# A change to a kernel

A Trainium2 kernel in raw Bass for eight cores. Each change is traced through the code before it is run; then its result is given, and at the end why.

## The inputs

The reference program's inputs, by name, type and shape, before any split over the cores:

~~~text
L0_attn_hidden_states: float32 [4, 512, 512]
L0_attn_Wq: float32 [512, 512]
L0_attn_Wkv: float32 [512, 32]
L0_attn_Wo: float32 [512, 512]
L0_ffn_route_w: float32 [8, 512]
L0_ffn_A: float32 [8, 16, 512]
L0_ffn_Bw: float32 [8, 512, 16]
L1_attn_w_qkv: float32 [1536, 512]
L1_attn_b_qkv: float32 [1536]
L1_attn_w_out: float32 [512, 512]
L1_attn_b_out: float32 [512]
L1_ffn_W_base: float32 [512, 512]
L1_ffn_b_base: float32 [512]
L1_ffn_lora_A: float32 [16, 8, 512]
L1_ffn_lora_B: float32 [16, 512, 8]
L1_ffn_router_W: float32 [16, 512]
L1_ffn_router_b: float32 [16]
L1_ffn_domain_prior: float32 [16]
L1_ffn_active: int32 [4]
~~~

## The kernel

This version passes the check below. Parts that the changes do not touch are left out, as marked.

~~~python
from contextlib import ExitStack
import numpy as np
import concourse.bass as bass
from concourse import mybir
F32 = mybir.dt.float32
F32R = mybir.dt.float32r
BF16 = mybir.dt.bfloat16
I32 = mybir.dt.int32
ALU = mybir.AluOpType
ACT = mybir.ActivationFunctionType
AX = mybir.AxisListType
CORES = 8
P = 128
BATCH, SEQ, D = 4, 512, 512
SHARERS = CORES // BATCH
KC = D // P
QT = SEQ // P
OWN = P // SHARERS
OWN_SEQ = SEQ // SHARERS
OT = OWN_SEQ // P
HEADS, HD = 32, 16
# ... lines 22 to 29 left out
UH = 4
UNITS = HEADS // UH
CH = P // HD
CHUNKS = HEADS // CH
STACKS = 5
PARTS = 3
# ... lines 36 to 38 left out
USED = MAX0 + PARTS
V0 = 64
KV_COLS = V0 + HD
GATED = E0 * R0 + E0
PICKED = Z1 + A1
# ... lines 44 to 55 left out
    at = {g: iter(steps) for g in "AB"}
# ... lines 57 to 63 left out
class Attention:
    def __init__(self, tag, own_k, width, groups, half, pieces, done_with, first, alone, buffers, views=None):
        self.first, self.alone, self.buffers = first, alone, buffers
        self.tag, self.own_k, self.width, self.half = tag, own_k, width, half
        self.queries = width * QT
        self.rows = self.queries // P
# ... lines 70 to 80 left out
        self.at = {item: i for i, item in enumerate(order)}
        self.max_at = {item: i for i, item in enumerate(x for x in order if x[0] == "A")}
    def keys(self, g):
        qt = self.groups[g][0]
        return (qt + 1) * P * (QT // self.rows)
ATT0 = Attention(
    "m_", False, P,
    [(0, (0, 1, 2, 3)), (1, (0, 1)), (1, (2, 3))] + [(qt, (j,)) for qt in (2, 3) for j in range(UH)], 5,
    [(0, (0, 1)), (0, (2, 3)), (1, (1, 2)), (1, (3,)), (2, (2, 3)), (3, (3,))], (2, 4, 5, 6), 4, 3, 3)
ATT1 = Attention(
    "h_", True, OWN,
    [(0, (0, 1)), (0, (2, 3))] + [(1, (j,)) for j in range(UH)], 4,
    [(kt, (0, 1, 2, 3)) for kt in range(QT)],
    (1, 2, 3, 4), 6, 4, 2, (2, 2, 4, 4))
def macaron(nc, w, out):
# ... lines 96 to 108 left out
    with ctx:
        x = sb("x", [P, QT, D])
        act_high, act_low = split("act", [P, KC, SEQ])
        ident, identb = sb("ident", [P, P]), sb("identb", [P, P], BF16)
# ... lines 113 to 120 left out
        w_b1 = sb("w_b1", [Z1 + 1, D])
        gate_b = sb("gate_b", [P, A1])
        b_qk1 = sb("b_qk1", [P, 2 * CHUNKS])
        b_o1 = sb("b_o1", [P, D])
        b_v1 = sb("b_v1", [P, CHUNKS])
        sums = sb("sums", [P, 2, SEQ // HD])
        neg_max = sb("neg_max", [P, QT, UH])
        nm_parts = sb("nm_parts", [P, PARTS * UH * QT], BF16)
        nm_rest = sb("nm_rest", [P, QT, UH])
        nm_rows = sb("nm_rows", [PARTS * UH * QT, P], BF16)
        key_parts = sb("key_parts", [1, 3, SEQ], BF16)
        slope, slope_rest = sb("slope", [HEADS, 2, HD]), sb("slope_rest", [HEADS, 1])
        slope_parts = sb("slope_parts", [HEADS, PARTS], BF16)
        rest = sb("rest", [P, SEQ])
        number8 = sb("number8", [P, E0])
        mx, pick = sb("mx", [P, QT]), sb("pick", [P, QT])
        hit, gate = sb("hit", [P, QT, E0]), sb("gate", [P, QT, E0])
# ... lines 138 to 140 left out
        def shared(first, then):
            made = []
            sizes = [sum((2 if t == BF16 else 4) * int(np.prod(s[1:])) for _, s, t in each) for each in (first, then)]
            with ExitStack() as c:
                made.append([sb(n, s, t, c) for n, s, t in first])
            with ExitStack() as c:
                made.append([sb(n, s, t, c) for n, s, t in then])
            sb(first[0][0] + "_place", [P, max(sizes) // 4])
            return made
        def pair(name, shape):
            return [(name + "_high", shape, F32R), (name + "_low", shape, F32R)]
        full = [P, KC, D]
        (w_ar0, w_b0), (x_own,) = shared([("w_ar0", [P, KC, GATED], F32), ("w_b0", [P, D], F32)],
# ... lines 154 to 160 stand in the diff
        (key_rows, v_first, vv0, k_parts0, slope_rows), (vv1,) = shared(
            [("key_rows", [4, SEQ], F32), ("v_first", [KV_COLS, SEQ], F32), ("vv0", [P, QT, HD, 2], F32),
             ("k_parts0", [HD, TERMS, SEQ], BF16), ("slope_rows", [HEADS, TERMS, SEQ], BF16)],
            [("vv1", [P, QT, HEADS, HD, 2], F32)])
        (q0, kv0, o0), kv1 = shared([("w_q0", full, F32), ("w_kv0", [P, KC, KV_COLS], F32), ("w_o0", full, F32)],
                                    pair("w_v1", full) + pair("w_k1", full))
        w_v1, w_k1 = kv1[0:2], kv1[2:4]
        half_w = [P, KC, D // 2]
        first, then = shared(
            pair("w_q0", full) + pair("w_kv0", [P, KC, KV_COLS])
            + [("Qs0", [USED, STACKS, UH, SEQ], BF16)] + pair("w_o0", full)
            + [("staged", half_w, F32)] + pair("cut", half_w),
            pair("w_base", full) + [("gap", [P, D + P], F32)]
            + [("Qs1", [USED, STACKS, UH, OWN_SEQ], BF16), ("Ks1", [USED, STACKS, UH, SEQ], BF16)] + pair("w_q1", full))
# ... lines 175 to 183 left out
        (lora_a, lora_b), (o_raw,) = shared([("lora_a", [P, D], F32), ("lora_b", [P, D], F32)], [("o_raw", [P, 2, SEQ], F32)])
        (rout,), (wzT,) = shared([("rout", [E1, D], F32)], [("wzT", [Z1 + 1, QT, P], F32)])
# ... lines 186 to 188 left out
        Y = [ps(f"Y{t}", [P, 512]) for t in range(QT)]
        pS = [ps(f"S{i}", [P, 2, 512]) for i in range(2)]
        Z = [pS[t // 2][:, t % 2, :] for t in range(QT)]
        turning, pO = Y[0:3], Y[3]
        slope_dram = dram("slope_terms", (TERMS, HEADS, SEQ), BF16)
        inv_dram = {"m_": dram("inv0", (CHUNKS, CH, SEQ)), "h_": dram("inv1", (CHUNKS, CH, OWN_SEQ))}
        cut_dram = {n: dram(n + "_cut", (2, P, KC, D)) for n in ("w_q1", "w_o1")}
# ... lines 196 to 207 left out
        ln_names = "s_ln xhat xt_ready xt_high "
        F = {"a_": sems("ab_", ln_names + "up_done s_gate wh_done wt_ready wt_done y_ready x_done"),
             "c_": sems("cd_", ln_names + "xt_low z_ready s_gate s_mix lg_done ex_done wz_done wt_ready wt_done y_ready x_done"),
             "p_": sems("pq_", ln_names + "xt_low v_ready v_done")}
        F.update({"b_": F["a_"], "d_": F["c_"], "q_": F["p_"]})
        def nth(tag, t):
            return t + 1 + (QT if tag in ("b_", "d_", "q_") else 0)
# ... lines 215 to 221 stand in the diff
            AT[at.tag] = s
        HEAD0 = [("Q", 0), ("K", 0)] + [("Q", c) for c in range(1, CHUNKS)]
        HEAD1 = [(kind, c) for c in range(CHUNKS) for kind in "KQ"]
        BANKS0 = [Z[0], Z[3], Z[1], Z[2], Y[3]]
        BANKS1 = [Z[0], Z[2], Z[1], Z[3], Y[3], Z[2], Z[3], Y[3]]
        BANK_BEFORE1 = {5: 1, 6: 3, 7: 4}
        START = steps_of("a_", FFN0) + steps_of("p_", ("ln", "T"))
# ... lines 229 to 233 left out
        def tile_of(t):
            return slice(t * P, (t + 1) * P)
        def x_of(tag):
            return x_own if tag == "d_" else x
        def head_items(at):
            return HEAD1 if at.own_k else HEAD0
        def head_bank(at, i):
            return (BANKS1 if at.own_k else BANKS0)[i]
        Q_TERMS, K_TERMS = ((0, 3, 5), (1, 4), (2,)), ((0, 1, 2), (3, 4), (5,))
        def term_slots(at, kind, c):
            if not at.own_k and kind == "K":
                return k_parts0
            parts = q_parts0 if not at.own_k else q_parts1 if kind == "Q" else k_parts1
            return parts[:, TERMS * (c % at.buffers):TERMS * (c % at.buffers + 1)]
        def term(at, kind, c, i):
            return term_slots(at, kind, c)[:, i, 0:at.queries if kind == "Q" else SEQ]
# ... lines 250 to 252 left out
        def scores_view(at, i):
            kt, members = at.pieces[i]
            buf, wide = pS[i % 2], at.queries - kt * at.width
            if not at.own_k:
# ... lines 257 to 261 left out
        def probs_of(at, kt, members):
            if not at.own_k:
                return probs[kt % 2][:, (members[0] - kt) * UH * P:(members[-1] + 1 - kt) * UH * P].rearrange("p (b w) -> p b w", w=UH * P)
            wide = at.queries - kt * at.width
            view = probs[kt % 2][:, 0:UH * wide].rearrange("p (j w) -> p j w", w=wide)
            each = at.views[kt]
            return view if each == len(members) else view.rearrange("p (i j) w -> p i j w", j=each)
        def probs_for(at, kt, j):
            wide = at.queries - kt * at.width
            if at.own_k:
                return probs[kt % 2][:, j * wide:(j + 1) * wide]
            return probs[kt % 2][:, 0:UH * wide].rearrange("p (b j w) -> p b j w", j=UH, w=P)[:, :, j, :]
# ... lines 274 to 279 left out
        def stack_loaded(eng, at, n):
            eng.wait_ge(AT[at.tag]["slopes_in"], 16)
            eng.wait_ge(AT[at.tag]["loaded"][n % STACKS], (UH + n // STACKS * (UH + 1)) * 16)
            if at.own_k:
                eng.wait_ge(AT[at.tag]["keys_loaded"][n % STACKS], (n // STACKS + 1) * UH * 16)
# ... lines 285 to 290 left out
        def load_heads(eng, at, n, kind, stack, out_sem):
            for j in range(UH):
                slots = term_slots(at, kind, n // 2)
                eng.dma_start(stack[0:SLOPE0, n % STACKS, j, :], slots[(n % 2) * UH + j::CH]).then_inc(out_sem, 16)
        def queries(at, n):
            return (Qs1 if at.own_k else Qs0)[:, n % STACKS]
        def keys(at, n, j, rows, cols):
            return Ks1[0:rows, n % STACKS, j, cols] if at.own_k else k_all[0:rows, cols]
        with nc.Block() as block:
            @block.tensor
            def _(pe):
                def products(dst, factors, start=True, stop=True):
                    for i, (a, b) in enumerate(factors):
                        last = pe.matmul(dst, a, b, start=start and i == 0, stop=stop and i == len(factors) - 1)
                    return last
# ... lines 306 to 311 left out
                def act_cols(cols):
                    return lambda k: (act_high[:, k, cols], act_low[:, k, cols])
                def keep_busy(count):
                    for _ in range(count):
                        pe.matmul(Z[3].rearrange("p (k q) -> p k q", q=P), identb[:],
                                  identb[:].unsqueeze(1).broadcast_to([P, 512 // P, P]), start=True, stop=True)
                def turn_rows(tag, t):
                    s = F[tag]
                    keep_busy(BUSY.get((tag, "T", t), 0))
                    pe.wait_ge(s["xhat"], nth(tag, t))
                    for k in range(KC):
                        last = pe.transpose(Y[t][:, k * P:(k + 1) * P], xhat[:, t, k * P:(k + 1) * P], ident[:])
                    last.then_inc(s["xt_ready"], 1)
                def up(tag, t):
# ... lines 326 to 329 left out
                    products(Y[t][:, 0:GATED], [(xT[:, k, tile_of(t)], w_ar0[:, k, :]) for k in range(KC)]
                             ).then_inc(s["up_done"], 1)
                def turn_gated(tag, t):
                    s = F[tag]
                    pe.wait_ge(s["wh_done"], nth(tag, t))
                    pe.transpose(Y[t][:, 0:P], wh[:, t, :], ident[:]).then_inc(s["wt_ready"], 1)
# ... lines 336 to 352 left out
                def turn_mixed(tag, t):
                    s = F[tag]
                    pe.wait_ge(s["wz_done"], nth(tag, t))
                    pe.transpose(Z[t][0:Z1, 0:P], wz[:, t, :], ident[:]).then_inc(s["wt_ready"], 1)
# ... lines 357 to 360 left out
                def values_of_tile(tag, t):
# ... lines 362 to 366 left out
                    products(Y[t][:], thrice(act_cols(tile_of(t)), lambda k: (w_v1[0][:, k, :], w_v1[1][:, k, :]))
                             ).then_inc(s["v_ready"], 1)
                def output(at, t, chunks):
                    s, weights = AT[at.tag], w_o1 if at.own_k else w_o0
                    pe.wait_ge(s["norm_done"], chunks[-1] + 1 + (t if chunks[-1] == CHUNKS - 1 else 0))
                    if chunks[0] == 0:
                        if t == QT - 1:
                            pe.wait_ge(s["o_done"], UNITS)
                        if t == 0:
                            for item in at.items[-TURNS:]:
                                item_read(pe, at, item)
                            if at.own_k:
                                pe.wait_ge(cut_in["w_o1"], 2 * KC * 16)
                            else:
                                pe.wait_ge(high0, 3)
                                pe.wait_ge(low0, 2 + CHUNKS)
                    last = products(Y[t][:], thrice(act_cols(tile_of(t)), lambda k: (weights[0][:, k, :], weights[1][:, k, :]), chunks),
                                    start=chunks[0] == 0, stop=chunks[-1] == CHUNKS - 1)
                    if chunks[-1] == CHUNKS - 1:
                        last.then_inc(s["out_done"], 1)
                run = {"T": turn_rows, "up": up, "down": down, "z": low_rank, "base": base, "experts": experts, "V": values_of_tile}
                def step(tag, name, tiles):
                    for t in tiles:
                        if name == "turn":
                            (turn_gated if tag in ("a_", "b_") else turn_mixed)(tag, t)
                        elif name == "out":
                            output(ATT0 if tag == "m_" else ATT1, t, range(CHUNKS - 1, CHUNKS))
                        elif name in run:
                            run[name](tag, t)
                def project(at, i, kind, c, tokens=slice(0, SEQ)):
                    s = AT[at.tag]
                    cols = slice(c * P, (c + 1) * P)
                    if not at.own_k:
                        weights = w_kv0 if kind == "K" else w_q0
                        cols = slice(0, KV_COLS) if kind == "K" else cols
                    else:
                        weights = w_k1 if kind == "K" else w_q1
                    if at.own_k and kind == "Q":
                        moving = lambda k: tuple(a[:, k, :].rearrange("p (t q) -> p t q", q=P)[:, :, 0:OWN] for a in (act_high, act_low))
                        tokens = slice(0, at.queries)
                    else:
                        moving = lambda k: (act_high[:, k, tokens], act_low[:, k, tokens])
                    if at.own_k and i in BANK_BEFORE1:
                        pe.wait_ge(s["rest_done"], BANK_BEFORE1[i] + 1)
                    last = products(head_bank(at, i)[0:cols.stop - cols.start, tokens],
                                    thrice(lambda k: (weights[0][:, k, cols], weights[1][:, k, cols]), moving))
                    if tokens.stop == (at.queries if kind == "Q" else SEQ):
                        last.then_inc(s["proj"], 1)
                def max_scores(at, n, lo, hi):
                    s = AT[at.tag]
                    for g in range(lo, hi):
# ... lines 418 to 423 left out
                        wide, mask = at.keys(g), causal_own if at.own_k else causal
                        masked = SHARERS * P if at.own_k else P
                        view = turning[at.at[item] % 3][:, 0:len(heads) * wide].rearrange("p (h k) -> p h k", k=wide)
                        for i, j in enumerate(heads):
                            pe.matmul(view[:, i, :], queries(at, n)[0:MAX0, j, tile_of(qt)],
                                      keys(at, n, j, MAX0, slice(0, wide)), start=i == 0, stop=False)
                        pe.matmul(view[:, :, wide - masked:wide], identb[:],
                                  mask[:].unsqueeze(1).broadcast_to([P, len(heads), masked]),
                                  start=False, stop=True).then_inc(s["ready"], 1)
                def max_rows(at, n):
# ... lines 434 to 436 left out
                    rows = PARTS * UH * at.rows
                    pe.matmul(turning[at.at[item] % TURNS][0:rows, 0:P], nm_parts[:, 0:rows], identb[:], start=True, stop=True
                              ).then_inc(s["ready"], 1)
                def scores(at, n, i):
# ... lines 441 to 446 left out
                    if at.own_k:
                        each, wide = at.views[kt], at.queries - kt * at.width
                        for a in range(0, len(members), each):
                            bank = pS[i % 2][:, a // each, 0:each * wide].rearrange("p (j w) -> p j w", w=wide)
                            for b in range(each):
                                j = members[a + b]
                                pe.matmul(bank[:, b, :], keys(at, n, j, USED, tile_of(kt)), queries(at, n)[:, j, kt * at.width:at.queries],
                                          start=b == 0, stop=False)
                            last = pe.matmul(bank[:, :, 0:at.width], identb[:],
                                             causal_t[:, 0:at.width].unsqueeze(1).broadcast_to([P, each, at.width]),
                                             start=False, stop=True)
                    else:
                        for b, qt in enumerate(members):
                            bank = pS[i % 2][:, b, :].rearrange("p (j w) -> p j w", w=P)
                            last = pe.matmul(bank, keys(at, n, 0, USED, tile_of(kt)), queries(at, n)[:, :, tile_of(qt)],
                                             start=True, stop=qt != kt)
                            if qt == kt:
                                last = pe.matmul(bank, identb[:], causal_t[:].unsqueeze(1).broadcast_to([P, UH, P]), start=False, stop=True)
                    last.then_inc(s["s_ready"], 1)
                def values(at, n, kt):
# ... lines 467 to 470 left out
                    if kt == 0 and n == 0:
                        pe.wait_ge(s["rest_done"], len(head_items(at)))
                    for j in range(UH):
                        v = (vv1[:, kt, n * UH + j] if at.own_k else vv0[:, kt]).rearrange("p d s -> p (d s)")
                        last = pe.matmul(pO[32 * j:32 * (j + 1), kt * at.width:at.queries], v, probs_for(at, kt, j),
                                         start=kt == 0, stop=kt == QT - 1)
                    last.then_inc(s["pv_done"], 1)
# ... lines 478 to 487 stand in the diff
                    max_scores(at, 1, 0, at.half)
                    for n in range(UNITS):
                        ahead, after = n + 1 < UNITS, n + 2 < UNITS
                        two = NP - QT
                        scores(at, n, 0)
                        if n == 0:
                            pe.wait_ge(s["rest_done"], len(head_items(at)) - 1)
                            if not at.own_k:
                                pe.wait_ge(s["v_read"], 1)
# ... lines 497 to 524 left out
                            max_scores(at, n + 2, 2, at.half)
                        if not ahead:
                            for t in range(2, at.rows - 1):
                                output(at, t, range(EARLY))
                        values(at, n, 3)
                    pe.wait_ge(s["exp_done"], UNITS * NP)
                    gather(at, UNITS - 2)
                    for t in range(at.rows):
# ... lines 533 to 538 stand in the diff
                        pe.matmul(Y[0][:, k * PICKED:k * PICKED + Z1], lora_a[:, k * P:(k + 1) * P],
                                  sel_er[:].rearrange("p a r -> p (a r)"), start=k == 0, stop=True, skip_group_check=True)
                        last = pe.matmul(Y[0][:, k * PICKED + Z1:(k + 1) * PICKED], rout[:, k * P:(k + 1) * P], sel_e16[:],
                                         start=False, stop=True, skip_group_check=True)
                    last.then_inc(picked, 1)
                    pe.matmul(Y[1][0:Z1, :], sel_er[:].rearrange("p a r -> p (a r)"), lora_b[:], start=True, stop=True).then_inc(picked, 1)
                    pe.matmul(Y[2][:, 0:A1], bias_bc[:], sel_e16[:], start=True, stop=True).then_inc(picked, 1)
                def project_group(tiles):
# ... lines 547 to 564 left out
                pe.wait_ge(low0, 1 + CHUNKS)
# ... lines 566 to 568 left out
                pe.wait_ge(s["v_in"], 1)
                for t in range(QT):
                    last = pe.transpose(Z[3][:, t * HD:(t + 1) * HD],
                                        v_first[V0:KV_COLS, tile_of(t)], ident[V0:KV_COLS, V0:KV_COLS])
                last.then_inc(s["v_ready"], 1)
                pe.wait_ge(s["kv_in"], 16)
# ... lines 575 to 594 left out
                for i, (kind, c) in enumerate(HEAD1):
# ... lines 596 to 603 left out
                    project(ATT1, i, kind, c, slice(first_half.stop, SEQ) if i in EARLY_KEYS else slice(0, SEQ))
# ... lines 605 to 608 left out
            def _(act):
                def take_rows(tag, t):
                    s = F[tag]
                    act.wait_ge(s["xt_ready"], nth(tag, t))
                    act.copy((xT if tag in ("a_", "b_") else act_high)[:, :, tile_of(t)],
                             Y[t][:].rearrange("p (k q) -> p k q", k=KC)).then_inc(s["xt_high"], 1)
                def take_turned(tag, t):
                    s = F[tag]
                    act.wait_ge(s["wt_ready"], nth(tag, t))
                    if tag in ("a_", "b_"):
                        act.copy(whT[:, t, :], Y[t][:, 0:P]).then_inc(s["wt_done"], 1)
                    else:
                        act.copy(wzT[0:Z1, t, :], Z[t][0:Z1, 0:P]).then_inc(s["wt_done"], 1)
                def take_values(tag, t):
                    s = F[tag]
                    act.wait_ge(s["v_ready"], t + 1)
                    act.copy(vv1[:, t, :, :, 0], Y[t][:].rearrange("p (h d) -> p h d", h=HEADS)).then_inc(s["v_done"], 1)
# ... lines 626 to 635 left out
                def high(at, i):
                    s, (kind, c) = AT[at.tag], head_items(at)[i]
                    rows, wide = slice(0, HD if kind == "K" and not at.own_k else P), at.queries if kind == "Q" else SEQ
                    act.wait_ge(s["proj"], i + 1)
                    if c >= at.buffers:
                        for n in (2 * (c - at.buffers), 2 * (c - at.buffers) + 1):
                            if kind == "Q":
                                act.wait_ge(s["loaded"][n], UH * 16)
                            else:
                                act.wait_ge(s["keys_loaded"][n], UH * 16)
                    dst, src = term(at, kind, c, (Q_TERMS if kind == "Q" else K_TERMS)[0][0]), head_bank(at, i)[rows, 0:wide]
                    if at.own_k:
                        col = c + (CHUNKS if kind == "K" else 0)
                        act.activation(dst, src, ACT.Identity, bias=b_qk1[:, col:col + 1]).then_inc(s["hi_done"], 1)
                    else:
                        act.copy(dst, src).then_inc(s["hi_done"], 1)
                def high_again(at, i):
# ... lines 653 to 655 left out
                    act.copy(again(at, kind, c), h.unsqueeze(1).broadcast_to([h.shape[0], 2, h.shape[1]]))
                def middle(at, i):
# ... lines 658 to 660 left out
                    act.copy(m, rest[0:m.shape[0], 0:m.shape[1]]).then_inc(s["mid_done"], 1)
                def middle_again(at, i):
# ... lines 663 to 665 left out
                    act.copy(term(at, kind, c, two), term(at, kind, c, one)).then_inc(s["again_done"], 1)
                def take_picked():
                    act.wait_ge(picked, 1)
                    act.copy(w_z1[0][:].rearrange("p k m -> p (k m)"), Y[0][:, 0:KC * PICKED]).then_inc(pick_read, 1)
                    act.wait_ge(picked, 2)
                    act.copy(w_b1[0:Z1, :], Y[1][0:Z1, :]).then_inc(pick_read, 1)
                    act.wait_ge(picked, 3)
                    act.copy(gate_b[:], Y[2][:, 0:A1]).then_inc(pick_read, 1)
                def copy_max(at, n):
# ... lines 675 to 678 left out
                    rows = PARTS * UH * at.rows
                    act.copy(nm_rows[0:rows, :], turning[at.at[("M", n)] % TURNS][0:rows, 0:P]).then_inc(s["rows_out"], 1)
# ... lines 681 to 687 left out
                def units(at):
                    s, NP = AT[at.tag], len(at.pieces)
                    for n in range(UNITS):
                        for i in range(NP - 2):
                            exps(at, n, i)
                        if n + 1 < UNITS:
                            copy_max(at, n + 1)
                        exps(at, n, NP - 2)
                        exps(at, n, NP - 1)
                        if n >= 2:
# ... lines 698 to 703 stand in the diff
                        for i, (m, (h, _)) in enumerate(((kv0, w_kv0), (q0, w_q0))):
                            act.wait_ge(got_raw0[i], 16)
                            act.copy(h[:], m[:]).then_inc(high0, 1)
                    if tag == "select":
                        act.wait_ge(s_pick, 1)
                        act.activation(lprior[:], prior[:], ACT.Ln).then_inc(prior_log, 1)
                s = AT["m_"]
# ... lines 711 to 717 left out
                act.copy(v_first[V0:KV_COLS, :], head_bank(ATT0, 1)[V0:KV_COLS, :]).then_inc(s["v_in"], 1)
# ... lines 719 to 748 left out
            def _(dve):
                V_SCALE = (1024.0 / 27.0) ** 2
                LN = 9
                def norm(tag, tiles):
                    s, G = F[tag], len(tiles)
                    base = (nth(tag, tiles[0]) - 1) * LN
                    def each(i, op):
                        for j, t in enumerate(tiles):
# ... lines 757 to 759 left out
                    def statistics(t, v, y, a):
                        if tag == "a_":
                            dve.wait_ge(got_x[t], 16)
                        elif tag in ("b_", "d_"):
                            dve.wait_ge(AT["m_" if tag == "b_" else "h_"]["x_done"], t + 1)
                        else:
                            before = {"p_": "a_", "c_": "b_", "q_": "c_"}[tag]
                            dve.wait_ge(F[before]["x_done"], nth(before, t))
# ... lines 768 to 770 left out
                    each(2, lambda t, v, y, a: dve.tensor_scalar(v, mean_var[:, t, 1:2], EPS, V_SCALE, ALU.add, ALU.mult))
                    each(3, lambda t, v, y, a: dve.tensor_scalar(y.bitcast(I32), v.bitcast(I32), -0.5, RSQRT_MAGIC + SIGN_BIT,
                                                                 ALU.mult, ALU.add))
                    each(4, lambda t, v, y, a: dve.scalar_tensor_tensor(a, y, v, y, ALU.mult, ALU.mult))
                    each(5, lambda t, v, y, a: dve.scalar_tensor_tensor(a, a, -10.0 / 3.0, a, ALU.add, ALU.mult))
                    each(6, lambda t, v, y, a: dve.scalar_tensor_tensor(y, a, 5.0, y, ALU.add, ALU.mult))
                    each(7, lambda t, v, y, a: dve.scalar_tensor_tensor(a, y, v, y, ALU.mult, ALU.mult))
                    each(8, lambda t, v, y, a: dve.scalar_tensor_tensor(y, a, -64.0 / 3.0, y, ALU.add, ALU.mult))
                    for j, t in enumerate(tiles):
                        dve.wait_ge(s["s_ln"], base + (LN - 1) * G + j + 1)
                        dve.tensor_scalar(xhat[:, t, :], x_of(tag)[:, t, :], mean_var[:, t, 0:1], ln_y[:, t:t + 1],
                                          ALU.subtract, ALU.mult).then_inc(s["xhat"], 1)
                def low_rows(tag, tiles):
# ... lines 784 to 786 left out
                    for t in tiles:
                        dve.wait_ge(s["xt_high"], nth(tag, t))
                        dve.tensor_tensor(act_low[:, :, tile_of(t)], Y[t][:].rearrange("p (k q) -> p k q", k=KC),
                                          act_high[:, :, tile_of(t)].bitcast(F32), ALU.subtract).then_inc(s["xt_low"], 1)
                def route(tag, tiles):
                    s, G = F[tag], len(tiles)
                    base = 4 * (nth(tag, tiles[0]) - 1)
                    def each(i, op):
                        for j, t in enumerate(tiles):
# ... lines 796 to 801 left out
                    each(1, lambda t, lo, m, p: dve.scalar_tensor_tensor(hit[:, t, :], lo, m, number8[:], ALU.is_ge, ALU.mult))
                    each(2, lambda t, lo, m, p: dve.tensor_reduce(p, hit[:, t, :], AX.X, ALU.min))
                    each(3, lambda t, lo, m, p: dve.tensor_scalar(gate[:, t, :], number8[:], p, m, ALU.is_equal, ALU.mult))
                    each(4, lambda t, lo, m, p: dve.tensor_tensor(wh[:, t, :].rearrange("p (e r) -> p e r", e=E0),
                                                                  Y[t][:, 0:E0 * R0].rearrange("p (e r) -> p e r", e=E0),
                                                                  gate[:, t, :].unsqueeze(2).broadcast_to([P, E0, R0]), ALU.mult))
                def add_half(tag, tiles):
                    s = F[tag]
                    for t in tiles:
                        xt = x_of(tag)[:, t, :]
                        dve.wait_ge(s["y_ready"], nth(tag, t))
                        dve.scalar_tensor_tensor(xt, Y[t][:], 0.5, xt, ALU.mult, ALU.add).then_inc(s["x_done"], 1)
                def logits(tag, tiles):
                    s = F[tag]
                    for t in tiles:
                        dve.wait_ge(s["z_ready"], nth(tag, t))
                        dve.tensor_tensor(lg[:, t, :], Z[t][:, Z1:PICKED], gate_b[:], ALU.add).then_inc(s["s_gate"], 1)
# ... lines 819 to 821 left out
                def mix(tag, tiles):
                    s, G = F[tag], len(tiles)
                    base = 2 * (nth(tag, tiles[0]) - 1)
                    for t in tiles:
                        dve.wait_ge(s["ex_done"], nth(tag, t))
                        dve.reciprocal(rs[:, t:t + 1], sm[:, t:t + 1]).then_inc(s["s_mix"], 1)
                    for j, t in enumerate(tiles):
                        dve.wait_ge(s["s_mix"], base + j + 1)
                        dve.tensor_scalar(al[:, t, :], ex[:, t, :], rs[:, t:t + 1], 2.0, ALU.mult, ALU.mult).then_inc(s["s_mix"], 1)
                    for j, t in enumerate(tiles):
                        dve.wait_ge(s["s_mix"], base + G + j + 1)
                        dve.tensor_tensor(wz[:, t, :].rearrange("p (a r) -> p a r", a=A1),
                                          Z[t][:, 0:Z1].rearrange("p (a r) -> p a r", a=A1),
                                          al[:, t, :].unsqueeze(2).broadcast_to([P, A1, R1]), ALU.mult).then_inc(s["wz_done"], 1)
                def add_output(tag, tiles):
                    s = AT[tag]
                    for t in tiles:
                        xt = (x_own if tag == "h_" else x)[:, t, :]
                        dve.wait_ge(s["out_done"], t + 1)
                        if tag == "h_":
                            dve.wait_ge(s["s_bias"], t + 1)
                        dve.tensor_tensor(xt, Y[t][:], xt, ALU.add).then_inc(s["x_done"], 1)
# ... lines 844 to 846 left out
                def low(at, i):
# ... lines 848 to 850 left out
                    rows, wide = slice(0, h.shape[0]), h.shape[1]
                    src, left = head_bank(at, i)[rows, 0:wide], rest[rows, 0:wide]
# ... lines 853 to 855 left out
                    if at.own_k:
                        col = c + (CHUNKS if kind == "K" else 0)
                        dve.scalar_tensor_tensor(left, src, b_qk1[:, col:col + 1], h, ALU.add, ALU.subtract).then_inc(s["rest_done"], 1)
                    else:
                        dve.tensor_tensor(left, src, h, ALU.subtract).then_inc(s["rest_done"], 1)
                    if i < at.alone:
                        dve.tensor_copy(again(at, kind, c), h.unsqueeze(1).broadcast_to([rows.stop, 2, wide]))
# ... lines 863 to 877 left out
                def split_max(at, n):
                    s = AT[at.tag]
                    parts = nm_parts[:, 0:PARTS * UH * at.rows].rearrange("p (i h t) -> p i t h", i=PARTS, h=UH)
                    found, left = neg_max[:, 0:at.rows, :], nm_rest[:, 0:at.rows, :]
# ... lines 882 to 891 left out
                def normalise_rest(at):
                    for t in range(at.rows // 2, at.rows):
                        normalise_last(at, t)
                def invert_sums(at, c):
                    s = AT[at.tag]
                    for i in range(2):
                        dve.wait_ge(s["packed"][i], (c + 1) * 32)
                    view = sums[:, c % 2, 0:at.queries // HD]
                    dve.reciprocal(view, view).then_inc(s["inverted"], 1)
# ... lines 901 to 907 stand in the diff
                        dve.wait_ge(s["s_norm"], k + 2)
                        dve.scalar_tensor_tensor(l, o, b_v1[:, c:c + 1], h.bitcast(F32), ALU.add, ALU.subtract).then_inc(s["norm_done"], 1)
                    else:
                        dve.tensor_copy(h, o).then_inc(s["s_norm"], 1)
                        dve.wait_ge(s["s_norm"], k + 2)
                        dve.tensor_tensor(l, o, h.bitcast(F32), ALU.subtract).then_inc(s["norm_done"], 1)
# ... lines 914 to 926 stand in the diff
                    split_max(at, 0)
                    if not at.own_k:
                        dve.wait_ge(s["v_ready"], 1)
                        dve.tensor_copy(vv0[:, :, :, 0], Z[3][:, 0:QT * HD].rearrange("p (t d) -> p t d", t=QT)).then_inc(s["v_read"], 1)
                    for i in range(4, len(head_items(at))):
                        low(at, i)
                    maxima(at, 1, 0, at.half)
                    for n in range(UNITS):
# ... lines 935 to 938 left out
                            invert_sums(at, n // 2 - 1)
                        if at.own_k and 2 <= n < 2 + OT:
                            if n == 2:
                                dve.wait_ge(own_in, QT * 16)
                            xt = x_own[:, n - 2, :]
                            dve.tensor_tensor(xt, xt, b_o1[:], ALU.add).then_inc(s["s_bias"], 1)
                        if n + 2 < UNITS:
# ... lines 946 to 951 stand in the diff
                    ins.then_inc(s_pick, 1)
                    dve.wait_ge(s_pick, k)
                def picks_first():
                    dve.wait_ge(got_raw1, 7 * 16)
                    dve.wait_ge(iotas, 3)
                    one(1, dve.tensor_scalar(prior[:], prior[:], 1e-12, None, ALU.add))
                    one(2, dve.tensor_copy(act_f[:], act_i[:]))
                    one(3, dve.tensor_scalar(act_n[:], act_f[:], 0.0, float(E1), ALU.is_lt, ALU.mult))
# ... lines 960 to 963 left out
                def picks_rest():
# ... lines 965 to 969 left out
                    one(12, dve.tensor_tensor(sel_er[:], sel_e[:].unsqueeze(2).broadcast_to([P, A1, R1]),
                                              sel_r[:].unsqueeze(1).broadcast_to([P, A1, R1]), ALU.mult))
# ... lines 972 to 974 left out
                    one(15, dve.tensor_scalar(bias_bc[:], ones16[:], rb[:, 0:1], None, ALU.mult))
                    one(16, dve.memset(wzT[Z1:Z1 + 1, :, :], 1.0))
                def query_weights_low(c):
                    cols = slice(c * P, (c + 1) * P)
                    dve.wait_ge(high0, 2)
                    dve.tensor_tensor(w_q0[1][:, :, cols], q0[:, :, cols], w_q0[0][:, :, cols].bitcast(F32), ALU.subtract).then_inc(low0, 1)
# ... lines 981 to 1001 left out
                dve.tensor_scalar(causal[:], pos_row[:, 0:P], pos_col[:, 0:1], MASKED, ALU.is_gt, ALU.mult).then_inc(masks, 1)
                dve.tensor_scalar(causal_t[:], pos_row[:, 0:P], pos_col[:, 0:1], MASKED, ALU.is_lt, ALU.mult).then_inc(masks, 1)
                dve.tensor_scalar(causal_own[:], pos_row[:], pos_col[:, 1:2], MASKED, ALU.is_gt, ALU.mult).then_inc(masks, 1)
# ... lines 1005 to 1021 left out
            def _(pool):
                places = {"w_v1": w_v1, "w_k1": w_k1, "w_base": w_base}
                def half_cols(i):
                    return slice(HALVES[i][1] * (D // 2), (HALVES[i][1] + 1) * (D // 2))
                def load_half(i):
                    pool.dma_start(staged[:], w[HALVES[i][0]].rearrange("(c p) m -> p c m", p=P)[:, :, half_cols(i)]).then_inc(got_staged, 16)
                def split_half(i):
                    name, cols = HALVES[i][0], half_cols(i)
                    cuts = sum(n not in places for n, _ in HALVES[:i])
                    if name in places:
                        h, l = (p[:, :, cols] for p in places[name])
# ... lines 1033 to 1039 left out
                    for k in range(KC):
                        last = pool.tensor_copy(h[:, k], staged[:, k])
                    last.then_inc(split1, 1)
                    pool.wait_ge(split1, 2 * i + 1)
                    for k in range(KC):
                        last = pool.tensor_tensor(l[:, k], staged[:, k], h[:, k].bitcast(F32), ALU.subtract)
                    last.then_inc(split1, 1)
# ... lines 1047 to 1049 left out
                    if name not in places:
                        for p in range(2):
                            pool.dma_start(cut_dram[name][p, :, :, cols], cut[p][:].bitcast(F32)).then_inc(cut_stored, 16)
                pool.memset(ident[:], 0.0).then_inc(zeroed, 1)
# ... lines 1054 to 1058 left out
                for m in (ident, identb):
# ... lines 1060 to 1079 left out
                pool.tensor_copy(slope_rows[:].rearrange("h (k i) t -> h k i t", i=PARTS),
                                 slope_parts[:].unsqueeze(1).unsqueeze(3).broadcast_to([HEADS, TERMS // PARTS, PARTS, SEQ])
# ... lines 1082 to 1085 left out
                for k in range(KC):
                    last = pool.tensor_copy(w_o0[0][:, k], o0[:, k])
                last.then_inc(high0, 1)
                pool.wait_ge(high0, 3)
                for k in range(KC):
                    for half in (slice(0, D // 2), slice(D // 2, D)):
                        last = pool.tensor_tensor(w_o0[1][:, k, half], o0[:, k, half], w_o0[0][:, k, half].bitcast(F32), ALU.subtract)
                last.then_inc(low0, 1)
                pool.wait_ge(low0, 2 + CHUNKS)
                for i in range(len(HALVES)):
                    split_half(i)
                pool.wait_ge(AT["m_"]["out_done"], QT)
                for t in range(QT):
                    pool.memset(vv1[:, t, :, :, 1], 1.0).then_inc(ones_in, 1)
                for n in range(UNITS):
                    terms_done(pool, ATT1, HEAD1.index(("K", n // 2)))
                    if n == 0:
                        pool.wait_ge(AT["m_"]["out_done"], QT)
# ... lines 1104 to 1106 left out
            def _(sp):
                def chunks(name):
                    return w[name].rearrange("(c p) m -> p c m", p=P)
                def load_stack(at, n):
                    s, stack = AT[at.tag], Qs1 if at.own_k else Qs0
# ... lines 1112 to 1114 left out
                    if n >= STACKS:
                        sp.dma_start(stack[SLOPE0:MAX0, n % STACKS], slope_dram[:, n * UH:(n + 1) * UH, 0:at.queries]
                                     ).then_inc(s["loaded"][n % STACKS], 16)
                def load_slopes(at):
                    stack = (Qs1 if at.own_k else Qs0)[SLOPE0:MAX0]
                    sp.dma_start(stack.rearrange("k n j t -> k (n j) t"), slope_dram[:, 0:STACKS * UH, 0:at.queries]
                                 ).then_inc(AT[at.tag]["slopes_in"], 16)
                def load_max(at, n):
                    s, rows = AT[at.tag], PARTS * UH * at.rows
                    sp.wait_ge(s["rows_out"], n + 1)
                    sp.dma_start(queries(at, n)[MAX0:USED, :, :], nm_rows[0:rows, :]).then_inc(s["max_in"], 16)
                def pack(at, n):
                    s, c, r = AT[at.tag], n // 2, (n % 2) * UH * HD
                    rows = slice(r, r + UH * HD)
                    if n % 2 == 0 and c >= 2:
                        sp.wait_ge(s["norm_done"], c - 1)
                        sp.wait_ge(s["inv_out"], (c - 1) * 16)
                    sp.wait_ge(s["o_done"], n + 1)
                    sp.dma_start(sums[rows, c % 2, 0:at.queries // HD], o_raw[1:P:2 * HD, n % 2, 0:at.queries]
                                 ).then_inc(s["packed"][n % 2], 16)
                    sp.dma_start(oT[rows, c % 2, 0:at.queries], o_raw[0:P:2, n % 2, 0:at.queries]).then_inc(s["packed"][n % 2], 16)
                def store_inverses(at, c):
                    s = AT[at.tag]
                    sp.wait_ge(s["inverted"], c + 1)
                    sp.dma_start(inv_dram[at.tag][c].rearrange("h (d q) -> (h d) q", d=HD), sums[:, c % 2, 0:at.queries // HD]
                                 ).then_inc(s["inv_out"], 16)
                def load_inverses(at, c):
                    s = AT[at.tag]
# ... lines 1143 to 1149 stand in the diff
                    for n in range(UNITS):
                        if n + 1 < UNITS:
                            load_max(at, n + 1)
                        if n % 2 == 0 and n >= 2:
                            store_inverses(at, n // 2 - 1)
                            load_inverses(at, n // 2 - 1)
                        if at.own_k and 1 <= n <= KC:
# ... lines 1157 to 1161 left out
                        if n // 2 < CHUNKS - 1:
# ... lines 1163 to 1173 left out
                for k in range(2):
                    sp.dma_start(slope[:, k, :], w["slopes"][:, k, :, 0:HD]).then_inc(got_slope, 16)
# ... lines 1176 to 1189 left out
                for k in range(3):
                    sp.dma_start(k_all[SLOPE0 + k * PARTS:SLOPE0 + (k + 1) * PARTS, :],
                                 key_parts[:, k:k + 1, :].broadcast_to([1, PARTS, SEQ])).then_inc(keys_in, 16)
# ... lines 1193 to 1199 left out
                sp.dma_start(k_all[0:SLOPE0, :], k_parts0[:]).then_inc(s["kv_in"], 16)
# ... lines 1201 to 1203 left out
                sp.wait_ge(s["out_done"], QT)
# ... lines 1205 to 1208 left out
                sp.dma_start(Ks1[SLOPE0:USED].rearrange("k n j t -> k (n j) t"),
                             k_all[SLOPE0:USED, :].unsqueeze(1).broadcast_to([USED - SLOPE0, STACKS * UH, SEQ])).then_inc(keys1_in, 16)
                load_slopes(ATT1)
                for t in range(QT):
                    sp.wait_ge(F["c_"]["x_done"], t + 1)
# ... lines 1214 to 1217 left out
                for t in range(OT):
                    sp.wait_ge(F["d_"]["x_done"], nth("d_", t))
                    sp.dma_start(out[t], x_own[:, t, :]).then_inc(stored, 16)
                sp.wait_ge(stored, OT * 16)
HALVES = [("w_q1", 0), ("w_v1", 0), ("w_q1", 1), ("w_v1", 1), ("w_o1", 0), ("w_k1", 0), ("w_o1", 1), ("w_k1", 1),
# ... lines 1223 to 1225 left out
def kernel(**inputs):
# ... lines 1227 to 1229 left out
    def by_dim(m):
        return m.reshape(*m.shape[:-1], CHUNKS, CH, HD).swapaxes(-1, -2).reshape(m.shape)
# ... lines 1232 to 1234 left out
    slopes = (HD ** 0.5 * 2.0 ** (-0.25 * np.arange(1, HEADS + 1))).astype(np.float32)
    hi = (slopes.view(np.uint32) & np.uint32(0xFFFFF000)).view(np.float32)
    same = {
        "ar0": np.concatenate([g["L0_ffn_A"].reshape(E0 * R0, D).T, g["L0_ffn_route_w"].T], axis=1),
        "b0": g["L0_ffn_Bw"].transpose(0, 2, 1).reshape(E0 * R0, D),
        "wq0": by_dim(g["L0_attn_Wq"]),
        "wkv0": np.concatenate([kv[:, :HD]] * 3 + [np.zeros_like(kv[:, :HD]), kv[:, HD:]], axis=1),
        "wo0": g["L0_attn_Wo"],
        "w_q1": by_dim(wqkv[:, :D]),
        "w_k1": by_dim(wqkv[:, D:2 * D]),
        "w_v1": wqkv[:, 2 * D:],
        "w_o1": g["L1_attn_w_out"].T,
        "bqk1": np.concatenate([by_dim(b_qkv[:D]), by_dim(b_qkv[D:2 * D])]).reshape(2 * CHUNKS, P).T,
        "bv1": b_qkv[2 * D:].reshape(CHUNKS, P).T,
# ... lines 1249 to 1251 left out
        "lora_a": g["L1_ffn_lora_A"].reshape(E1 * R1, D),
        "lora_b": g["L1_ffn_lora_B"].transpose(0, 2, 1).reshape(E1 * R1, D),
# ... lines 1254 to 1280 left out
    rows = np.stack([r.results[c]["out_x"] for c in range(CORES)]).reshape(BATCH, SHARERS, QT, OWN, D)
    return np.ascontiguousarray(rows.transpose(0, 2, 1, 3, 4).reshape(BATCH, SEQ, D))
~~~

## The check

Each version is built for the chip and then run in the instruction-level simulator with its race detector on. The run must end, and the outputs must be finite and agree with the reference within bounds. A version can fail by a data race, a semaphore race, a deadlock, NaN or inf, wrong values, a read of memory that it has not written, or a refusal by the build. The simulator fills memory that was never written with NaN and refuses most reads of bytes that still belong to an earlier tile.

## Change 1, to the kernel above

~~~diff
--- before.py
+++ after.py
@@ -154,7 +154,7 @@
                                          [("x_own", [P, OT, D], F32)])
         (q_parts0,), (q_parts1, k_parts1) = shared([("q_parts0", [P, 3 * TERMS, SEQ], BF16)],
                                                    [("q_parts1", [P, 2 * TERMS, OWN_SEQ], BF16), ("k_parts1", [P, 2 * TERMS, SEQ], BF16)])
-        (xhat,), (oT, den) = shared([("xhat", [P, QT, D], F32)], [("oT", [P, 2, SEQ], F32), ("den", [P, 2, SEQ], F32)])
+        (xhat,), (oT, den, last_inv) = shared([("xhat", [P, QT, D], F32)], [("oT", [P, 2, SEQ], F32), ("den", [P, SEQ], F32), ("last_inv", [P, QT, P], F32)])
         (xT, wh, whT), probs = shared([("xT", [P, KC, SEQ], F32), ("wh", [P, QT, E0 * R0], F32), ("whT", [P, QT, P], F32)],
                                       [("probs0", [P, UH * SEQ], F32), ("probs1", [P, UH * (SEQ - P)], F32)])
         k_all = sb("k_all", [USED, SEQ], BF16)
@@ -215,7 +215,7 @@
         AT = {}
         for at in (ATT0, ATT1):
             s = sems(at.tag, "proj hi_done rest_done mid_done lo_done again_done ready bank_read s_split max_split rows_out max_in slopes_in s_ready exp_done pv_done o_done "
-                             "gathered inverted inv_out inv_in norm_done s_norm out_done x_done " + ("s_bias" if at.own_k else "kv_in v_in v_ready v_read"))
+                             "gathered turned_sums last_inverted last_wide spread inverted inv_out inv_in norm_done s_norm out_done x_done " + ("s_bias" if at.own_k else "kv_in v_in v_ready v_read"))
             s["keys_loaded"] = [sem(f"{at.tag}keys_loaded{i}") for i in range(STACKS if at.own_k else 0)]
             s["loaded"] = [sem(f"{at.tag}loaded{i}") for i in range(STACKS)]
             s["packed"] = [sem(f"{at.tag}packed{i}") for i in range(2)]
@@ -478,10 +478,17 @@
                 def gather(at, n):
                     s, r = AT[at.tag], (n % 2) * UH * HD
                     pe.wait_ge(s["o_done"], n + 1)
-                    for i, bank in enumerate(Z[0:2]):
-                        last = pe.matmul(bank[r:r + UH * HD, 0:at.queries], ident[:, i:P:2], o_raw[:, n % 2, 0:at.queries],
-                                         start=True, stop=True)
-                    last.then_inc(s["gathered"], 1)
+                    for t in range(at.rows):
+                        last = pe.matmul(Z[1][:, t * CH + (n % 2) * UH:t * CH + (n % 2 + 1) * UH], o_raw[:, n % 2, tile_of(t)],
+                                         ident[:, 1:P:2 * HD], start=True, stop=True)
+                    last.then_inc(s["turned_sums"], 1)
+                    pe.matmul(Z[0][r:r + UH * HD, 0:at.queries], ident[:, 0:P:2], o_raw[:, n % 2, 0:at.queries],
+                              start=True, stop=True).then_inc(s["gathered"], 1)
+                def spread_inverses(at):
+                    s = AT[at.tag]
+                    for t in range(at.rows):
+                        pe.wait_ge(s["last_wide"], t + 1)
+                        pe.transpose(Z[2 + t // 2][:, tile_of(t)], last_inv[:, t, :], ident[:]).then_inc(s["spread"], 1)
                 def units(at):
                     G, NP, s = len(at.groups), len(at.pieces), AT[at.tag]
                     mid = (at.half + G + 1) // 2
@@ -533,6 +540,8 @@
                         output(at, t, range(EARLY if t < max(2, at.rows - 1) else 0, CHUNKS - 1))
                         if t == 0:
                             gather(at, UNITS - 1)
+                        if t == 1:
+                            spread_inverses(at)
                 def pick_active():
                     pe.wait_ge(s_pick, PICKS)
                     for k in range(KC):
@@ -698,6 +707,10 @@
                             act.wait_ge(s["packed"][n % 2], (n // 2) * 32)
                         act.wait_ge(s["pv_done"], (n + 1) * QT)
                         act.copy(o_raw[:, n % 2, 0:at.queries], pO[:, 0:at.queries]).then_inc(s["o_done"], 1)
+                    act.wait_ge(s["last_inverted"], 1)
+                    for t in range(at.rows):
+                        act.copy(last_inv[:, t, :].rearrange("p (h d) -> p h d", h=CH),
+                                 hit[:, t, :].unsqueeze(2).broadcast_to([P, CH, HD])).then_inc(s["last_wide"], 1)
                 for (tag, name), tiles in merged(START, GROUPS, START_ORDER):
                     step(tag, name, tiles)
                     if tag == "cut":
@@ -901,7 +914,7 @@
                 def normalise(at, c, src, cols, inverses, k):
                     s, o = AT[at.tag], oT[:, c % 2, cols]
                     h, l = act_high[:, c, cols], act_low[:, c, cols]
-                    dve.tensor_tensor(o, src, den[:, inverses, cols], ALU.mult).then_inc(s["s_norm"], 1)
+                    dve.tensor_tensor(o, src, inverses, ALU.mult).then_inc(s["s_norm"], 1)
                     dve.wait_ge(s["s_norm"], k + 1)
                     if at.own_k:
                         dve.tensor_scalar(h, o, b_v1[:, c:c + 1], None, ALU.add).then_inc(s["s_norm"], 1)
@@ -914,13 +927,19 @@
                 def normalise_chunk(at, c):
                     dve.wait_ge(AT[at.tag]["inv_in"], (c + 1) * 16)
                     cols = slice(0, at.queries)
-                    normalise(at, c, oT[:, c % 2, cols], cols, 0, 2 * c)
+                    normalise(at, c, oT[:, c % 2, cols], cols, den[:, cols], 2 * c)
                 def normalise_last(at, t):
-                    s, c, k, cols = AT[at.tag], CHUNKS - 1, 2 * (CHUNKS - 1) + 3 * t, tile_of(t)
+                    s, c, cols = AT[at.tag], CHUNKS - 1, tile_of(t)
+                    dve.wait_ge(s["spread"], 2 * (t // 2) + 2)
+                    normalise(at, c, oT[:, c % 2, cols], cols, Z[2 + t // 2][:, cols], 2 * (c + t) + 1)
+                def invert_last(at):
+                    s = AT[at.tag]
+                    dve.wait_ge(s["turned_sums"], 2)
+                    dve.reciprocal(hit[:, 0:at.rows, :], Z[1][:, 0:at.rows * CH].rearrange("p (t h) -> p t h", h=CH)
+                                   ).then_inc(s["last_inverted"], 1)
                     dve.wait_ge(s["gathered"], 2)
-                    dve.reciprocal(den[:, 1, cols], Z[1][:, cols]).then_inc(s["s_norm"], 1)
-                    dve.wait_ge(s["s_norm"], k + 1)
-                    normalise(at, c, Z[0][:, cols], cols, 1, k + 1)
+                    dve.tensor_copy(oT[:, (CHUNKS - 1) % 2, 0:at.queries], Z[0][:, 0:at.queries]).then_inc(s["s_norm"], 1)
+                    dve.wait_ge(s["s_norm"], 2 * (CHUNKS - 1) + 1)
                 def units(at):
                     G, s = len(at.groups), AT[at.tag]
                     maxima(at, 0, 0, G)
@@ -946,6 +965,7 @@
                             maxima(at, n + 2, 0, at.half)
                         if n % 2 == 1 and n >= 3:
                             normalise_chunk(at, (n - 3) // 2)
+                    invert_last(at)
                     for t in range(at.rows // 2):
                         normalise_last(at, t)
                 def one(k, ins):
@@ -1143,7 +1163,7 @@
                     sp.wait_ge(s["inv_out"], (c + 1) * 16)
                     if c:
                         sp.wait_ge(s["norm_done"], c)
-                    sp.dma_start(den[:, 0, 0:at.queries], inv_dram[at.tag][c].unsqueeze(1).broadcast_to([CH, HD, at.queries])
+                    sp.dma_start(den[:, 0:at.queries], inv_dram[at.tag][c].unsqueeze(1).broadcast_to([CH, HD, at.queries])
                                  ).then_inc(s["inv_in"], 16)
                 def units(at):
                     load_max(at, 0)
~~~

### Trace

1. Hunks in order.
 - `shared`: `den` goes from [P, 2, SEQ] to [P, SEQ], and `last_inv` [P, QT, P] is new, both overlaying `xhat`.
 - Semaphores: `turned_sums`, `last_inverted`, `last_wide` and `spread` are added per attention.
 - PE `gather`: transposed sums go to Z[1], values to Z[0]. `spread_inverses` transposes `last_inv` into Z[2] and Z[3].
 - PE `units` tail: `spread_inverses` runs after output t == 1.
 - ACT `units` tail: waits `last_inverted`, then widens `hit` into `last_inv`.
 - DVE `normalise`: `inverses` becomes an access pattern. `normalise_last` is rewritten, `invert_last` is new and is called after the unit loop.
 - SP `load_inverses`: writes `den[:, 0:at.queries]`.

2. Space. `xhat` takes 4·512·4 = 8192 B. The other side is `oT` 4096 + `den` 2048 + `last_inv` 2048 = 8192 B, so nothing grows. `oT` slot 0 lies on xhat tile 0, slot 1 on tile 1, `den` on tile 2 and `last_inv` on tile 3. `den` keeps the bytes of its old half 0.

3. Shapes in `gather`. `o_raw[:, n % 2, tile_of(t)]` is 128×128 stationary, and `ident[:, 1:P:2 * HD]` has columns 1, 33, 65 and 97. The values matmul writes head j at `32 * j` with pairs `(d s)`, so row 32j+1 is a sum for head j. The output is [128 queries, 4] at columns t·8 + (n%2)·4. For n=6, t=0 that is 0:4; for n=7, 4:8; for n=7, t=3, 28:32. `start=True` clears flags for the whole bank but not data, and every one of these matmuls is a group by itself, so earlier columns survive. The other matmul puts `ident[:, 0:P:2]`, 64 rows, at r=0 or 64 of Z[0], as before.

4. Is `hit` wide enough? It is [P, QT, E0]. `wh` [.., E0*R0] is transposed with a 128 identity and `number8` is [P, E0]; E0=8 is what the name implies, with CH = 128/16 = 8. The assignment of E0 is left out. `reciprocal` writes [P, rows, 8] from Z[1] columns 0:rows·8: 32 for ATT0, 16 for ATT1 (256 queries, rows=2). All were written by units 6 and 7.

5. Head order after spreading. ACT writes `last_inv[q, h·16+d] = hit[q, h]`; the transpose gives row h·16+d, column q. Z[0] rows are (n%2)·64 + j·16 + d, with h = (n%2)·4 + j. They match.

6. Can gather or spread hit banks still in use by scores? PE waits `exp_done >= UNITS * NP` before `gather(at, UNITS - 2)`, so every ACT read of pS is finished. Spread writes Z[2] for t=0,1 and Z[3] for t=2,3. DVE waits `2 * (t // 2) + 2`: 2 for t=0,1, and 4 for t=2,3. Both writes to a bank therefore complete before its first read. The Trainium skill on PSUM makes the same bank and quadrant the hazard; DVE on Z[2] beside PE on Z[3] is separate banks.

7. Z[1] and Z[0]. DVE waits `turned_sums` 2 and reads Z[1] while PE may write Z[0], a different bank. It then waits `gathered` 2 before copying Z[0]. PE has no later write there in this tail.

8. Cycle search. PE: output(0) needs `norm_done` 3, then gather(7) needs `o_done` 8; output(1) follows, then the waits on `last_wide` 1..rows. ACT raises `o_done` 8 before it waits for `last_inverted`. DVE finishes `normalise_chunk(at, 2)` at n=7, raising `norm_done` to 3, then enters `invert_last`, whose two waits PE feeds at t=0. ACT then issues 4 copies (ATT0) or 2 (ATT1); PE transposes; DVE goes on. `range(at.rows)` reaches t=1 in both attentions. No cycle appears.

9. `s_norm` counts. Three chunks give 6. The `tensor_copy` gives 7, and the wait is 2·3+1 = 7. `normalise_last` t=0 has k=7: the product gives 8 (wait 8), then 9 (wait 9). t=1 has k=9, t=3 has k=13. Each t adds two, so a stale `o` or `h` read is excluded.

10. Does the copy into `oT` slot 1 meet a leftover reader? Chunk 1 used that slot. `load_inverses` for chunk 2 waits `norm_done` 2, and DVE waits its `inv_in` 48 before chunk 2, so chunk 1's last read is complete. Packing stops at `n // 2 < CHUNKS - 1`, so no DMA writes chunk 3.

11. Operands. `dve.tensor_tensor(o, src, inverses, ALU.mult)` has SBUF `src` and PSUM `inverses`: one PSUM tensor input, within the skill's VectorE limit. It is in place at identical addresses. The ACT copy is SBUF to SBUF with a repeated source. The transpose is F32 to an F32 bank.

12. Overlay of `last_inv` on xhat tile 3. Earlier xhat is read by PE transposes, whose `xt_ready` ACT waited for in `take_rows` before attention. The later `b_` tile 3 write waits `x_done` 4 of `m_`, which depends on `norm_done` 7 and hence on `spread` 4. `hit` is rewritten by `route("b_")` only after its tile's output, which also follows the spread of that tile.

13. `oT` slot 1 now holds tiles 2 and 3 until `normalise_rest`. Could `b_` write xhat tile 1 first? The passing version writes the same slot 1 columns in `normalise_rest`, which would damage xhat tile 1 in that order unless PE had already read it. The step list is left out, so this is only indirect evidence.

14. `keep_busy` writes all of Z[3], which DVE now reads for t=2,3 in ATT0. Could it run before `normalise_rest` ends? It precedes the xhat wait in `turn_rows`. If PE issues the final `out` of t=3 first, its `norm_done` 7 wait closes the case. `BUSY` and the step order are left out, so no printed line produces the clash. ATT1 uses only Z[2], which `keep_busy` does not touch.

15. Weighing. Counts, shapes, banks and waits agree in both attentions. The riskiest new access is DVE's delayed read of Z[2]/Z[3], closed against its producer by `dve.wait_ge(s["spread"], 2 * (t // 2) + 2)`. What remains is an early reuse of Z[3] or `oT` slot 1 in unseen ordering. The forecast is a pass.

Verdict before the run: it passes the check (chance of passing: 80 in 100).

### Result

The version passed the check. It also gave the right result on a Trainium2 chip.

## Why change 1 passed

A near version failed with a data race:

~~~text
PsumBankConflict: PSUM bank conflict (core 0): DVE READ(S1) and the earlier PE WRITE(S1) both use PSUM bank 6, partitions 0-31, and nothing orders them: the earlier instruction is PE instruction #680 and engine DVE is only synchronized with PE instructions through #677.
Prior Instruction I-1014 :  PE Matmult wait:S[m_last_wide]>=4 out=[dt.float32@S1_set+384:[[1024, 128], [1, 128]]] in=[dt.float32@ident_set:[[128, 128], [1, 128]], dt.float32@last_inv_set+384:[[512, 128], [1, 128]]] start_tensor_calc=True stop_tensor_calc=True is_transpose=True tile_size=(128, 128) tile_position=(0, 0)  update:S[m_spread]++1
[cut]
~~~

From that version to this one:

~~~diff
--- before.py
+++ after.py
@@ -489,5 +489,5 @@
                     for t in range(at.rows):
                         pe.wait_ge(s["last_wide"], t + 1)
-                        pe.transpose(Z[2][:, tile_of(t)], last_inv[:, t, :], ident[:]).then_inc(s["spread"], 1)
+                        pe.transpose(Z[2 + t // 2][:, tile_of(t)], last_inv[:, t, :], ident[:]).then_inc(s["spread"], 1)
                 def units(at):
                     G, NP, s = len(at.groups), len(at.pieces), AT[at.tag]
@@ -931,6 +931,6 @@
                 def normalise_last(at, t):
                     s, c, cols = AT[at.tag], CHUNKS - 1, tile_of(t)
-                    dve.wait_ge(s["spread"], t + 1)
-                    normalise(at, c, oT[:, c % 2, cols], cols, Z[2][:, cols], 2 * (c + t) + 1)
+                    dve.wait_ge(s["spread"], 2 * (t // 2) + 2)
+                    normalise(at, c, oT[:, c % 2, cols], cols, Z[2 + t // 2][:, cols], 2 * (c + t) + 1)
                 def invert_last(at):
                     s = AT[at.tag]
~~~

The place that could most easily break is the bank that receives the transposed inverses. PE issues one transpose per tile while DVE is already multiplying by the earlier ones. In the near version every transpose wrote `Z[2]`, and DVE waited only for `t + 1`. Its message shows the result: a PE transpose that waits `m_last_wide` >= 4, so t=3, writes S1 in bank 6. DVE reads S1 while it is synchronized only through #677, three instructions before #680. That fits the read for t=0 after `spread` reached 1, which is likely the pair. The columns differ, but the bank does not.

Here `Z[2 + t // 2]` puts tiles 0 and 1 in one bank and tiles 2 and 3 in the next. `dve.wait_ge(s["spread"], 2 * (t // 2) + 2)` holds DVE until both writes of a bank are done: 2 for t=0 and 1, 4 for t=2 and 3. Both lines are needed: the split lets PE write `Z[3]` while DVE reads `Z[2]`. For ATT1 there are two tiles, so the total of 2 meets the only wait. The deciding rule, that two engines must not use one bank and quadrant unordered whatever the columns, is in the PSUM skill page and the message.

The trace in hindsight. The forecast was right. Step 6 decided it: it recounts the waits as 2 and 4 and pairs them with two writes per bank, exactly what the near version lacked. Step 12 has one loosely argued clause, "only after its tile's output, which also follows the spread of that tile": the output of t=0 waits `norm_done` 4, which follows `spread` 2, but reuse of `hit` is really about ACT's reads, and those come before the transposes through `last_wide`. The clause's facts stand. Steps 4, 13 and 14 rested on left-out lines: the value of E0, the step order and `BUSY`. The pass settles their doubts for the simulator. The chip run gave the right result, which does not by itself prove the order.

To carry over. When PE fills one PSUM bank in several writes while DVE consumes it piece by piece, check that DVE's wait counts the last write to that bank, not only the write of the columns it reads.
